# A change to a kernel

A Trainium2 kernel in raw Bass. Each change is traced through the code before it is run; then its result is given, and at the end why.

## The inputs

From the reference program:

~~~python
kernel_name = 'mk_hybrid_d1_jaxref_r8_fc5d6f'
~~~

The reference program's inputs, by name, type and shape:

~~~text
L0_attn_a_x: float32 [1, 2048, 128]
L0_attn_a_adaptive_scale: float32 [16]
L0_attn_a_Wq: float32 [1024, 128]
L0_attn_a_bq: float32 [1024]
L0_attn_a_Wk: float32 [1024, 128]
L0_attn_a_bk: float32 [1024]
L0_attn_a_Wv: float32 [1024, 128]
L0_attn_a_bv: float32 [1024]
L0_attn_a_Wo: float32 [128, 1024]
L0_attn_a_bo: float32 [128]
L0_attn_a_gamma: float32 [128]
L0_attn_a_beta: float32 [128]
L0_attn_b_w_aq: float32 [128, 8, 128]
L0_attn_b_w_ak: float32 [128, 8, 128]
L0_attn_b_w_av: float32 [128, 8, 128]
L0_attn_b_w_ao: float32 [8, 128, 128]
L0_ffn_W1: float32 [128, 512]
L0_ffn_b1: float32 [512]
L0_ffn_W2: float32 [512, 128]
L0_ffn_b2: float32 [128]
~~~

## The kernel

This version passes the check below. Parts that the changes do not touch are left out, as marked.

~~~python
from contextlib import ExitStack
import numpy as np
import concourse.bass as bass
from concourse import mybir
F32 = mybir.dt.float32
F32R = mybir.dt.float32r
F16 = mybir.dt.float16
I32 = mybir.dt.int32
ALU = mybir.AluOpType
ACT = mybir.ActivationFunctionType
X_AXIS = mybir.AxisListType.X
P = 128
T = 2048
D = 128
TILES = T // P
BLK = 512
BLOCKS = T // BLK
BT = BLK // P
EPS = 1e-5
HA, DA = 16, 64
SCALE_A = DA ** -0.5
ITER_A = HA // 2
UNITS_A = 2 * BLOCKS
STEPS_A = TILES // 2
G_A = UNITS_A * STEPS_A
SLOTS_A = 4
LAG_A = 3
PR_SLOTS = 3
HEAD_STEPS = (0, 4)
MOVES = 6
RINGS_A = 3
WV_AT = 2 * DA
WCOL = WV_AT + DA
V1_AT = 2
V2_AT = V1_AT + DA
VCOL = V2_AT + DA
HB, DB = 8, 128
V1B_AT = 2
V2B_AT = V1B_AT + DB
VB = V2B_AT + DB
ITER_B = HB // 2
UNITS_B = 2 * BLOCKS
MASKED = -65504.0
MASK_UNIT = 2.0 ** 15
LAG_B = 2
SLOTS_B = 4
PR_SLOTS_B = 3
INTER = 512
CH = INTER // P
SETTLE = [("y", 0), ("y", 1), ("y", 2), ("x", 0), ("x", 1), ("y", 3), ("x", 2), ("x", 3)]
SLOTS_LN = 8
LIFT = float(np.log(2.0 ** 8))
ROW_UNIT = 2.0 ** 15
LIFT_B = float(np.log(2.0 ** 4))
OUT_A = 3 * HB
SCALES_B = 3 * HB + 1
def steps_b(qb):
    return BT * (qb + 1)
G_B = 2 * sum(steps_b(q) for q in range(BLOCKS))
def ring_items_a(ul, step, first, last):
    hs, qb = divmod(ul, BLOCKS)
    ahead, at = (1, 2 * step + 4) if step < 6 else (2, 2 * step - 12)
    items = []
    if first and (ul, step) == (3, 3):
        items += [("total",)]
    if not (last and ul + ahead >= UNITS_A):
        items += [("max", ahead, at), ("max", ahead, at + 1)]
    if step == 6 and not (last and ul + 1 == UNITS_A):
        items += [("rows", 1)]
    if ((ul - 1) % UNITS_A) // BLOCKS == 1 and not (first and ul == 0):
        items += [("turned",)] if step == 3 else [("output",)] if step == 7 else []
    if not (last and hs == 1) and qb < 3 and step in HEAD_STEPS:
        part = HEAD_STEPS.index(step)
        items += [("project", 2 * qb + part)] if qb < 2 else [("values", part)]
    return items
def max_items_b(qb):
    return [(i, c) for i in range(BT) for c in range(qb + 1)]
PLAN_B = [
    ["2 2", "2", "2 T", "P O"],
    ["2 V", "2", "2 V", "2 2 2", "2 2", "T", "r2 3 P", "O"],
    ["3 3 3", "3", "3 3", "3", "3 3", "3 3 P T", "3", "3", "3 3", "P", "r3", "O"],
    ["0", "0 0", "P", "0", "P", "", "r0 1 T", "", "1 V", "1 P", "1", "1 1 1", "P", "", "1 V O", "r1"],
]
def plan_items_b():
    names = {"P": "project", "V": "values"}
    counts, items = {}, {}
    for qb, steps in enumerate(PLAN_B):
        for step, words in enumerate(steps):
            items[qb, step] = []
            for word in words.split():
                number = counts.get(word, 0)
                counts[word] = number + 1
                if word in names:
                    items[qb, step].append((names[word], number))
                elif word[0] == "r":
                    items[qb, step].append(("rows", int(word[1])))
                elif word == "T":
                    items[qb, step].append(("turned",))
                elif word == "O":
                    items[qb, step].append(("output",))
                else:
                    items[qb, step].append(("max", int(word), number))
    return items
SETTLED_STEPS = (7, 9)
ITEMS_OF_PLAN_B = plan_items_b()
def ring_items_b(ul, step, first, last):
    hs, qb = divmod(ul, BLOCKS)
    items = []
    for item in ITEMS_OF_PLAN_B[qb, step]:
        for_next = item[0] in ("project", "values") or item[0] in ("max", "rows") and item[1] < min(qb, 2)
        if for_next and last and hs == 1:
            continue
        if item[0] in ("turned", "output") and first and ul == 0:
            continue
        items.append(item)
    if last and ul == UNITS_B - 1 and step in SETTLED_STEPS:
        items.append(("settled", SETTLED_STEPS.index(step)))
    return items
def target_unit(ul, target):
    hs, qb = divmod(ul, BLOCKS)
    return (hs + (target < qb)) * BLOCKS + target
def count_items(items_of, units, steps_of, last=False):
    return sum(len(items_of(ul, s, False, last)) for ul in range(units) for s in range(steps_of(ul)))
RING_A = count_items(ring_items_a, UNITS_A, lambda ul: STEPS_A)
RING_A_LAST = count_items(ring_items_a, UNITS_A, lambda ul: STEPS_A, last=True)
# ... lines 126 to 135 left out
def number_items_a():
    table, n = {}, LEAD_A
    for it in range(ITER_A):
        for ul in range(UNITS_A):
            for step in range(STEPS_A):
                items = ring_items_a(ul, step, it == 0, it == ITER_A - 1)
                table[(it * UNITS_A + ul) * STEPS_A + step] = [(n + i, item) for i, item in enumerate(items)]
                n += len(items)
    assert n == END_A - 2
    return table
ITEMS_A = number_items_a()
def last_values_item(head):
    if head == 0:
        return VALUES_LEAD[1]
    return max(n for g in range((head - 1) * BLOCKS * STEPS_A, head * BLOCKS * STEPS_A)
               for n, item in ITEMS_A[g] if item[0] == "values")
PLACES_B = [(it, ul, step) for it in range(ITER_B) for ul in range(UNITS_B) for step in range(steps_b(ul % BLOCKS))]
def number_items_b():
    items_at, rows_of, values_of, n = {}, {0: ROWS_LEAD_B, 1: LEAD_B - 1}, {0: VALUES_AT[BLOCKS - 1]}, LEAD_B
    for g, (it, ul, step) in enumerate(PLACES_B):
        items_at[g] = []
        for item in ring_items_b(ul, step, it == 0, it == ITER_B - 1):
# ... lines 158 to 160 left out
            elif item[0] == "values":
# ... lines 162 to 164 left out
ITEMS_B, ROWS_OF_B, VALUES_OF_B, END_B = number_items_b()
# ... lines 166 to 174 left out
    it, ul, step = PLACES_B[g - delay]
    return [(it * 2 + ul // BLOCKS, n, item[1]) for n, item in ITEMS_B[g - delay] if item[0] == "project"]
def build(nc, x, adaptive_scale, Wq, bq, Wk, bk, Wv, bv, Wo, bo, gamma, beta,
          w_aq, w_ak, w_av, w_ao, W1, b1, W2, b2, rope_cos, rope_sin, out):
    ctx = ExitStack()
    with ctx:
# ... lines 181 to 189 left out
        VP = sb("VP", [P, 2, TILES, VCOL], F16)
        PAB = sb("PAB", [P, TILES * VB])
        PBUF = sb("PBUF", [P, 3 * 2 * BLK])
        WHB = sb("WHB", [P, HB, 3 * DB], F16)
        WLB = sb("WLB", [P, HB, 3 * DB], F16)
        wb_tmp = sb("wb_tmp", [P, 2, 3 * DB])
        swapped_b = sb("swapped_b", [P, 2, 2, DB], F16)
# ... lines 197 to 204 left out
        WOH = sb("WOH", [P, 8, D], F16)
        WOL = sb("WOL", [P, 8, D], F16)
        RAW = sb("RAW", [P, 4 * HA * DA])
# ... lines 208 to 210 left out
        HS = sb("HS", [P, BLOCKS, BLK], F16)
        LS = sb("LS", [P, BLOCKS, BLK], F16)
# ... lines 213 to 227 left out
        AB = sb("AB", [P, BT, DB])
# ... lines 229 to 254 left out
        KH16, KL16, QH16, QL16 = ([sb(f"{name}16_{i}", [P, T], F16) for i in range(2)]
# ... lines 256 to 262 left out
        wv_raw = RAW[:, HA * P:HA * P + HA * DA].rearrange("p (j c) -> p j c", c=P)
        wo_raw = RAW[:, HA * P + HA * DA:HA * P + 2 * HA * DA].rearrange("p (j c) -> p j c", c=P)
# ... lines 265 to 276 left out
        WQKB = RAW[:, 0:HB * 2 * DB].rearrange("p (h a c) -> p h a c", a=2, c=DB)
        WVB = RAW[:, HB * 2 * DB:HB * 3 * DB].rearrange("p (h c) -> p h c", c=DB)
# ... lines 279 to 281 left out
        VBS = PAB[:, :].bitcast(F16).rearrange("p (a t c) -> p a t c", a=2, c=VB)
# ... lines 283 to 296 left out
        ST = [pb(f"ST{i}", [P, 2 * BLK]) for i in range(2)]
        RING = [pb(f"RING{i}", [P, BLK]) for i in range(2)]
        OO = pb("OO", [P, 2 * BLK])
        O = [OO[:, 0:BLK], OO[:, BLK:2 * BLK]]
        RING3 = [RING[0], RING[1], O[1]]
        QUARTER = [ST[i // 2][:, (i % 2) * BLK:(i % 2 + 1) * BLK] for i in range(4)]
        SB = [QUARTER[0], QUARTER[1]]
        OB = [(O[0], QUARTER[2]), (O[1], QUARTER[2])]
# ... lines 305 to 348 left out
        parts_moved = [sem(f"parts_moved{i}") for i in range(BLOCKS)]
# ... lines 350 to 369 left out
        def phase(n):
            s = Phase()
            s.ring_put = sem(f"ring_put_{n}")
# ... lines 373 to 377 left out
            s.scores = sem(f"scores_{n}")
            s.exps = sem(f"exps_{n}")
# ... lines 380 to 383 left out
        sa, sbb = phase("a"), phase("b")
        def wait(eng, s, value):
            if not isinstance(value, int) or value > 0:
                eng.wait_ge(s, value)
        def move_queries(eng, hs, blk):
            q = slice(blk * BLK, (blk + 1) * BLK)
            high, low = HS[:, blk, :], LS[:, blk, :]
            for dst, src in ((QL16[hs][0:DA, q], high[0:DA, :]), (QL16[hs][DA:P, q], low[0:DA, :]),
                             (QH16[hs][DA:P, q], high[0:DA, :])):
                eng.dma_start(dst, src).then_inc(parts_moved[blk], 16)
        def move_keys(eng, hs, blk, moved):
            q = slice(blk * BLK, (blk + 1) * BLK)
            high, low = HS[:, blk, :], LS[:, blk, :]
            for dst, src in ((KH16[hs][0:DA, q], high[DA:P, :]), (KH16[hs][DA:P, q], high[DA:P, :]),
                             (KL16[hs][DA:P, q], low[DA:P, :])):
                eng.dma_start(dst, src).then_inc(moved[blk], 16)
        block = ctx.enter_context(nc.Block())
        @block.sync
        def _(sp):
# ... lines 403 to 405 left out
            sp.dma_start(wqk_raw[0:DA, :, :], Wq.rearrange("(h d) c -> d h c", d=DA)).then_inc(w_in, 16)
            sp.dma_start(wqk_raw[DA:P, :, :], Wk.rearrange("(h d) c -> d h c", d=DA)).then_inc(w_in, 16)
            sp.dma_start(braw[:, 0:DA], bq.rearrange("(h d) -> h d", d=DA)).then_inc(w_in, 16)
            sp.dma_start(braw[:, DA:P], bk.rearrange("(h d) -> h d", d=DA)).then_inc(w_in, 16)
# ... lines 410 to 420 left out
            wait(sp, wt_put, 8)
# ... lines 422 to 431 left out
            for g in range(ITER_A * G_A):
                head = g // STEPS_A // BLOCKS
                for n, item in ITEMS_A[g]:
                    if item[0] == "project":
                        sp.wait_ge(sa.ring_taken, n + 1)
                        wait(sp, sa.scores, head * BLOCKS * STEPS_A)
                        move_keys(sp, (head + 1) % 2, item[1], parts_moved)
                        move_queries(sp, (head + 1) % 2, item[1])
            wait(sp, sa.ring_taken, END_A)
# ... lines 441 to 444 left out
            for b in range(BLOCKS):
                wait(sp, x_ready, BLOCKS + b + 1)
                sp.dma_start(oout[:, b * BT:(b + 1) * BT, :], X[:, b * BT:(b + 1) * BT, :]).then_inc(out_done, 16)
            wait(sp, out_done, 16 * BLOCKS)
        @block.gpsimd
        def _(pool):
# ... lines 451 to 470 left out
            for i in range(2):
                ins = pool.memset(KL16[i][0:BT, :], ROW_UNIT)
            ins.then_inc(consts, 1)
            pool.memset(VP[:, :, :, 0:V1_AT], 1.0).then_inc(ones_set, 1)
            for i in range(4):
                pool.wait_ge(wh_ready, i + 1)
                pool.tensor_tensor(WL[:, i * 4:i * 4 + 4, 0:P], w_scaled[:, i * 4:i * 4 + 4, :],
                                   WH[:, i * 4:i * 4 + 4, 0:P], ALU.subtract).then_inc(wl_ready, 1)
# ... lines 479 to 483 left out
            def p_low(step, g):
                pool.wait_ge(sa.exps, g + 1)
                wait(pool, sa.pv, g - SLOTS_A + 1)
                s = step % SLOTS_A
                pool.tensor_tensor(PB[:, s, :], PRA[g % PR_SLOTS], PA[:, s, :], ALU.subtract
# ... lines 489 to 495 left out
            for g in range(ITER_A * G_A):
                u, step = divmod(g, STEPS_A)
                p_low(step, g)
            def scale_weights_b(head):
                pool.wait_ge(b_scaled, 1)
                pool.tensor_tensor(wb_tmp[:, head % 2, 0:2 * DB].rearrange("p (a c) -> p a c", c=DB),
                                   WQKB[:, head, :, :],
                                   b_up[:, 2 * head:2 * head + 2].unsqueeze(2).broadcast_to((P, 2, DB)), ALU.mult)
                at = 2 * HB + head
                pool.tensor_tensor(wb_tmp[:, head % 2, 2 * DB:3 * DB], WVB[:, head, :],
                                   b_up[:, at:at + 1].broadcast_to((P, DB)), ALU.mult).then_inc(wb_put, 1)
            def low_weights_b(head):
                pool.wait_ge(wb_high, head + 1)
                pool.tensor_tensor(WLB[:, head, :], wb_tmp[:, head % 2, :], WHB[:, head, :], ALU.subtract
# ... lines 510 to 524 left out
            half = DB // 2
            pool.wait_ge(wb_low, 1)
            for part, src in enumerate((WHB, WLB)):
                two = src[:, 0, 0:2 * DB].rearrange("p (a c) -> p a c", c=DB)
                pool.tensor_copy(swapped_b[:, part, :, 0:half], two[:, :, half:DB])
                pool.tensor_copy(swapped_b[:, part, :, half:DB], two[:, :, 0:half]).then_inc(swapped_ready, 1)
# ... lines 531 to 535 left out
            def low_b(hs, j, index, f):
                q = slice(j // 2 * BLK, (j // 2 + 1) * BLK)
                high, low = ((QH16, QL16), (KH16, KL16))[j % 2]
                pool.wait_ge(sbb.high_ready, index + 1)
                pool.tensor_tensor(low[hs][:, q], f, high[hs][:, q], ALU.subtract
# ... lines 541 to 548 left out
            pool.memset(VBS[:, :, :, 0:V1B_AT], 1.0).then_inc(ones_set, 1)
            for g, (it, ul, step) in enumerate(PLACES_B):
                c0 = max(0, step - BT * (ul % BLOCKS)) * P
                pool.wait_ge(sbb.exps, g + 1)
                wait(pool, sbb.pv, g - SLOTS_B + 1)
                pool.tensor_tensor(PAL[:, g % SLOTS_B, c0:BLK], PRB[g % PR_SLOTS_B][:, c0:BLK],
                                   PAH[:, g % SLOTS_B, c0:BLK], ALU.subtract).then_inc(p_low_ready_b, 1)
# ... lines 556 to 567 left out
        def _(act):
# ... lines 569 to 591 left out
            for half in range(2):
                act.activation(PAB[:, half * 8 * P:(half + 1) * 8 * P].rearrange("p (h c) -> p h c", c=P),
                               wqk_raw[:, half * 8:half * 8 + 8, :], ACT.Square, scale=16.0).then_inc(squared, 1)
# ... lines 595 to 597 left out
            def high_block(n, bank):
                act.wait_ge(xnt_put, n + 1)
                q = slice(n % BLOCKS * BLK, (n % BLOCKS + 1) * BLK)
# ... lines 601 to 612 left out
            for i in range(2):
                act.wait_ge(wt_put, 4 + i + 1)
                act.activation(WH[:, i * 8:(i + 1) * 8, WV_AT:WCOL], QUARTER[i].rearrange("p (a c) -> p a c", c=DA),
# ... lines 616 to 621 left out
            for i in range(3):
                part = slice(i * 8 * DB, (i + 1) * 8 * DB)
# ... lines 624 to 627 left out
            for g in range(ITER_A * G_A):
                u, step = divmod(g, STEPS_A)
                wait(act, p_low_ready, g - PR_SLOTS + 1)
                act.wait_ge(sa.scores, g + 1)
                head = u // BLOCKS
                scale = exp_scale[:, head:head + 1]
                act.activation(PRA[g % PR_SLOTS], ST[step % 2][:, :], ACT.Exp, scale=scale)
                wait(act, sa.pv, g - SLOTS_A + 1)
                act.activation(PA[:, step % SLOTS_A, :], ST[step % 2][:, :], ACT.Exp, scale=scale
                               ).then_inc(sa.exps, 1)
# ... lines 638 to 640 left out
            def relu(r, b, j):
                n = (r * BLOCKS + b) * CH + j
                act.wait_ge(hid_put, n + 1)
                wait(act, ffn_put, r * BLOCKS + b - 1)
# ... lines 645 to 687 left out
            def high_part_b(hs, j, index, scores_before, f):
                act.wait_ge(sbb.rope_summed, index + 1)
                wait(act, sbb.scores, scores_before)
                q = slice(j // 2 * BLK, (j // 2 + 1) * BLK)
                high = (QH16, KH16)[j % 2]
                act.activation(high[hs][:, q], f, ACT.Copy).then_inc(sbb.high_ready, 1)
            def values_high_b(hs, part, bank, item):
                act.wait_ge(sbb.ring_put, item + 1)
                act.activation(VBS[:, hs, part * BT:(part + 1) * BT, V1B_AT:V2B_AT],
                               bank[:, :].rearrange("p (t c) -> p t c", c=DB), ACT.Copy).then_inc(vb_high, 1)
# ... lines 698 to 723 left out
            for g, (it, ul, step) in enumerate(PLACES_B):
                hs, qb = divmod(ul, BLOCKS)
# ... lines 726 to 728 left out
                wait(act, p_low_ready_b, g - PR_SLOTS_B + 1)
                act.wait_ge(sbb.scores, g + 1)
                act.activation(PRB[g % PR_SLOTS_B][:, c0:BLK], SB[g % 2][:, c0:BLK], ACT.Exp, scale=scale)
                wait(act, sbb.pv, g - SLOTS_B + 1)
                act.activation(PAH[:, g % SLOTS_B, c0:BLK], SB[g % 2][:, c0:BLK], ACT.Exp, scale=scale
                               ).then_inc(sbb.exps, 1)
# ... lines 735 to 756 left out
        def _(dve):
# ... lines 758 to 769 left out
            def normalise(n, b, src=X, signal=xn_ready):
# ... lines 771 to 774 left out
                for i in range(BT):
                    ins = dve.tensor_scalar(XN[:, b * BT + i, :], src[:, b * BT + i, :], meanvar[:, slot, i, 0:1],
                                            rstd[:, slot, i:i + 1], ALU.subtract, ALU.mult)
# ... lines 778 to 780 left out
            for i in range(2):
                dve.memset(KL16[i][0:DA, :], 0.0)
                ins = dve.memset(QH16[i][0:DA, :], 0.0)
# ... lines 784 to 804 left out
            def bound_heads():
# ... lines 806 to 809 left out
                dve.tensor_tensor(biases[0:DA, :], RING[1][0:DA, 0:HA], score0[0:DA, :], ALU.mult)
                link(dve.tensor_copy(biases[DA:P, :], RING[1][DA:P, 0:HA]))
# ... lines 812 to 815 left out
                for _ in range(2):
                    link(dve.tensor_tensor(qk_sums[0:DA, :], qk_sums[0:DA, :], score0[0:DA, :], ALU.mult))
                dve.tensor_tensor(qk_parts[0:DA, 0, :], qk_sums[0:DA, :], bias_squares[0:DA, :], ALU.add
                                  ).then_inc(qk_summed, 1)
                dve.tensor_tensor(qk_parts[DA:P, 1, :], qk_sums[DA:P, :], bias_squares[DA:P, :], ALU.add
                                  ).then_inc(qk_summed, 1)
            def scale_heads():
# ... lines 823 to 835 left out
                dve.tensor_tensor(QKB[0:DA, :], biases[0:DA, :], qk_up[0:DA, 0, :], ALU.mult)
                link(dve.tensor_tensor(QKB[DA:P, :], biases[DA:P, :], qk_up[DA:P, 1, :], ALU.mult))
# ... lines 838 to 850 left out
            def low_block(count, b, bank):
                dve.wait_ge(xh_ready, count)
                q = slice(b * BLK, (b + 1) * BLK)
                dve.tensor_tensor(XL[:, q], bank[:, :], XH[:, q], ALU.subtract).then_inc(xnt_ready, 1)
            scale_heads()
            for i in range(4):
                dve.wait_ge(wt_put, i + 1)
                dve.tensor_tensor(w_scaled[:, i * 4:i * 4 + 4, :].rearrange("p h (a c) -> p h a c", c=DA),
                                  QUARTER[i].rearrange("p (h a c) -> p h a c", a=2, c=DA),
                                  qk_table[:, i * 4:i * 4 + 4, :].unsqueeze(3).broadcast_to((P, 4, 2, DA)),
                                  ALU.mult).then_inc(wt_dve, 1)
            power_of_two()
            def take_projected_a(head, blk, bank, item):
                dve.wait_ge(sa.ring_put, item + 1)
                if head > 0:
                    dve.wait_ge(keys_lead[blk], 3 * 16)
                    dve.wait_ge(parts_moved[blk], (head * MOVES - 3) * 16)
                bias = QKB[:, head:head + 1]
                link(dve.tensor_scalar(HS[:, blk, :], bank[:, :], bias, None, ALU.add))
                dve.scalar_tensor_tensor(LS[:, blk, :], bank[:, :], bias, HS[:, blk, :],
                                         ALU.add, ALU.subtract).then_inc(sa.ring_taken, 1)
            def take_values_a(hs, half, bank, item):
                dve.wait_ge(sa.ring_put, item + 1)
                vp = VP[:, hs, half * 8:half * 8 + 8, :]
                vf = bank[:, :].rearrange("p (t c) -> p t c", c=DA)
                link(dve.tensor_copy(vp[:, :, V1_AT:V2_AT], vf))
                dve.tensor_tensor(vp[:, :, V2_AT:VCOL], vf, vp[:, :, V1_AT:V2_AT], ALU.subtract
                                  ).then_inc(sa.ring_taken, 1)
            def take_max(s, bank, item, qt, c, width, chunks, last, unit):
                dve.wait_ge(s.ring_put, item + 1)
                dve.reduce_max(maxes[:, qt, c:c + 1], bank[:, 0:width], X_AXIS).then_inc(s.ring_taken, 1)
                if last:
                    dve.wait_ge(s.ring_taken, item + 1)
                    dve.tensor_reduce(negmax[:, :], maxes[:, :, 0:chunks], X_AXIS, ALU.max, negate=True
                                      ).then_inc(s.max_ready, 1)
                    dve.wait_ge(s.max_ready, unit + 1)
            def take_max_a(bank, item, i, unit):
                dve.wait_ge(sa.ring_put, item + 1)
                dve.reduce_max(maxes[:, i // BLOCKS, i % BLOCKS:i % BLOCKS + 1], bank[:, :], X_AXIS
                               ).then_inc(sa.ring_taken, 1)
                if i == 15:
                    dve.wait_ge(sa.ring_taken, item + 1)
                    dve.tensor_reduce(negmax[:, :], maxes[:, :, :], X_AXIS, ALU.max, negate=True
                                      ).then_inc(sa.max_ready, 1)
                    dve.wait_ge(sa.max_ready, unit + 1)
            def take_rows(s, bank, item, dst, lift):
                dve.wait_ge(s.ring_put, item + 1)
# ... lines 898 to 900 left out
            def take_turned(s, bank, item):
                dve.wait_ge(s.ring_put, item + 1)
                link(dve.tensor_copy(ATH[:, :], bank[:, :]))
                dve.tensor_tensor(ATL[:, :], bank[:, :], ATH[:, :], ALU.subtract).then_inc(s.ring_taken, 1)
            def take_turned_b(bank, item, head):
                dve.wait_ge(sbb.ring_put, item + 1)
                at = 2 * HB + head
                dve.tensor_scalar(AT[:, :], bank[:, :], b_down[:, at:at + 1], None, ALU.mult
                                  ).then_inc(sbb.ring_taken, 1)
            def sum_squares_b(i):
                dve.wait_ge(b_squared, i + 1)
                src = PBUF[:, i * 8 * DB:(i + 1) * 8 * DB].rearrange("p (h c) -> p h c", c=DB)
# ... lines 913 to 916 left out
            def split_wo():
                dve.wait_ge(wo_high, 1)
                dve.scalar_tensor_tensor(WOL[:, :, :], WoT, b_up[:, OUT_A:OUT_A + 1], WOH[:, :, :], ALU.mult,
                                         ALU.subtract).then_inc(wo_low, 1)
            def bound_heads_b(bank, item):
                dve.wait_ge(sa.ring_put, item + 1)
# ... lines 923 to 927 left out
            def scale_heads_b(part):
# ... lines 929 to 931 left out
                elif part == 1:
                    dve.tensor_scalar(b_up[:, :].bitcast(I32), b_exp[:, :].bitcast(I32), -1.0, float(199 << 23),
                                      ALU.mult, ALU.add)
                elif part == 2:
                    link(dve.tensor_scalar(b_down[:, :].bitcast(I32), b_exp[:, :].bitcast(I32), 1.0,
                                           float(55 << 23), ALU.mult, ALU.add))
                elif part == 3:
                    down = b_down[:, 0:2 * HB].rearrange("p (h a) -> p h a", a=2)
                    dve.scalar_tensor_tensor(exp_scale_b[:, :], down[:, :, 0], 1.0 / DB, down[:, :, 1], ALU.mult,
                                             ALU.mult)
                else:
                    up = b_up[:, 0:2 * HB].rearrange("p (h a) -> p h a", a=2)
                    dve.scalar_tensor_tensor(lifts_b[:, :], up[:, :, 0], LIFT_B * DB, up[:, :, 1], ALU.mult,
                                             ALU.mult).then_inc(b_scaled, 1)
            def take_output_a(bank, item, qb):
                dve.wait_ge(sa.ring_put, item + 1)
# ... lines 948 to 950 left out
            def take_output(s, bank, item, acc, qb):
                dve.wait_ge(s.ring_put, item + 1)
# ... lines 953 to 955 left out
            def normalise_a(ul, units_done):
                hs, qb = divmod(ul, BLOCKS)
                dve.wait_ge(sa.pv, units_done * STEPS_A)
                o = O[0][:, 0:BT * V2_AT].rearrange("p (q c) -> p q c", c=V2_AT)
                link(dve.reciprocal(rden[:, :], o[:, :, 0]))
                dve.tensor_tensor(A2[:, qb * BT:(qb + 1) * BT, hs * DA:(hs + 1) * DA], o[:, :, V1_AT:V2_AT],
                                  rden[:, :].unsqueeze(2).broadcast_to((P, BT, DA)), ALU.mult
# ... lines 963 to 965 left out
            for blk in range(2):
                take_projected_a(0, blk, RING3[blk % 3], blk)
                low_block(3 + blk, 2 + blk, O[blk])
            for blk in range(2, BLOCKS):
                take_projected_a(0, blk, RING3[blk % 3], blk)
            for i in range(2):
                dve.wait_ge(wv_high, i + 1)
                dve.scalar_tensor_tensor(WL[:, i * 8:(i + 1) * 8, WV_AT:WCOL],
                                         QUARTER[i].rearrange("p (a c) -> p a c", c=DA), vup[:, 0:1],
                                         WH[:, i * 8:(i + 1) * 8, WV_AT:WCOL], ALU.mult, ALU.subtract
                                         ).then_inc(wv_ready, 1)
            dve.wait_ge(consts, 4)
            for c in range(BLOCKS):
                for qt in range(BT):
                    n = BLOCKS + c * BT + qt
                    take_max_a(RING3[n % 3], n, qt * BLOCKS + c, 0)
# ... lines 982 to 985 left out
            take_rows(sa, RING3[ROWS_LEAD % 3], ROWS_LEAD, QH16[0][0:BT, 0:BLK], lifts[0:BT, 0:1])
            for half in range(2):
                n = VALUES_LEAD[half]
                take_values_a(0, half, RING3[n % 3], n)
                for i in (2 * half, 2 * half + 1):
                    n = MAX_LEAD[i]
                    take_max_a(RING3[n % 3], n, i, 1)
            dve.wait_ge(xbo, 2)
            for g in range(ITER_A * G_A):
                u, step = divmod(g, STEPS_A)
                head, qb = divmod(u, BLOCKS)
                if step == LAG_A and u:
                    normalise_a((u - 1) % UNITS_A, u)
# ... lines 999 to 1008 left out
                for n, item in ITEMS_A[g]:
                    bank = RING3[n % 3]
                    if item[0] == "total":
                        bound_heads_b(bank, n)
                    elif item[0] == "max":
                        take_max_a(bank, n, item[2], u + item[1])
                    elif item[0] == "rows":
                        nhead, nqb = divmod(u + 1, BLOCKS)
                        take_rows(sa, bank, n, QH16[nhead % 2][0:BT, nqb * BLK:(nqb + 1) * BLK],
                                  lifts[0:BT, nhead:nhead + 1])
                    elif item[0] == "project":
                        take_projected_a(head + 1, item[1], bank, n)
                    elif item[0] == "values":
                        take_values_a((head + 1) % 2, item[1], bank, n)
                    elif item[0] == "turned":
# ... lines 1024 to 1042 left out
            normalise_a(UNITS_A - 1, ITER_A * UNITS_A)
            settle(3)
            take_turned(sa, RING3[(END_A - 2) % 3], END_A - 2)
            settle(4)
            scale_and_shift(BLOCKS + 3)
            take_output_a(RING3[(END_A - 1) % 3], END_A - 1, BLOCKS - 1)
# ... lines 1049 to 1061 left out
            def take_projected_b(j, bank, item, index):
                dve.wait_ge(sbb.ring_put, item + 1)
                wait(dve, sbb.operands_ready, index - 1)
                s, r = j % 2, bank
                q = slice(j // 2 * BLK, (j // 2 + 1) * BLK)
                half = DB // 2
                dve.tensor_tensor(F[:, s, :], r[:, :], COS[:, q], ALU.mult)
                dve.tensor_tensor(SWAP[0:half, s, :], r[half:P, :], SIN[0:half, q], ALU.mult)
                dve.tensor_tensor(SWAP[half:P, s, :], r[0:half, :], SIN[half:P, q], ALU.mult
                                  ).then_inc(sbb.ring_taken, 1)
            def normalise_b(ul, steps_done):
                dve.wait_ge(sbb.pv, steps_done)
                three, fourth = OB[ul % 2]
                o = three[:, 0:3 * V2B_AT].rearrange("p (a c) -> p a c", c=V2B_AT)
                dve.reciprocal(rden[:, 0:3], o[:, :, 0])
                link(dve.reciprocal(rden[:, 3:4], fourth[:, 0:1]))
                dve.tensor_scalar(AB[:, 3, :], fourth[:, V1B_AT:V2B_AT], rden[:, 3:4], None, ALU.mult
                                  ).then_inc(sbb.fourth_taken, 1)
                dve.tensor_tensor(AB[:, 0:3, :], o[:, :, V1B_AT:V2B_AT],
                                  rden[:, 0:3].unsqueeze(2).broadcast_to((P, 3, DB)), ALU.mult
                                  ).then_inc(sbb.o_taken, 1)
            def take_values_b(hs, part, bank, item, count):
                dve.wait_ge(vb_high, count)
                v = VBS[:, hs, part * BT:(part + 1) * BT, :]
                dve.tensor_tensor(v[:, :, V2B_AT:VB], bank[:, :].rearrange("p (t c) -> p t c", c=DB),
                                  v[:, :, V1B_AT:V2B_AT], ALU.subtract).then_inc(sbb.ring_taken, 1)
            def settle_ffn(b):
                take_ffn(0, b)
                dve.wait_ge(x_ready, b + 1)
                dve.wait_ge(var_ready, 3 * BLOCKS + b)
                statistics(3 * BLOCKS + b, b, X)
                scale_and_shift(3 * BLOCKS + b)
            def take_block_b(b):
                for i in range(2):
                    j, item = 2 * b + i, PROJECT_AT[b] + 2 * i
                    q = slice(b * BLK, (b + 1) * BLK)
                    dve.wait_ge(sbb.ring_put, item + 1)
                    wait(dve, sbb.operands_ready, j - 3)
                    dve.tensor_tensor(F_LEAD[j % 4], RING3B[item % 3][:, :], COS[:, q], ALU.mult
                                      ).then_inc(sbb.ring_taken, 1)
                    dve.wait_ge(sbb.ring_put, item + 2)
# ... lines 1103 to 1128 left out
            for i, (qt, c) in enumerate(max_items_b(1)):
                n = ROWS_LEAD_B + 1 + i
                take_max(sbb, RING3B[n % 3], n, qt, c, BLK if c < 1 else (qt + 1) * P, 2, i == 2 * BT - 1, 1)
# ... lines 1132 to 1135 left out
            def take_settled(b, bank, item):
                dve.wait_ge(sbb.ring_put, item + 1)
                dve.tensor_copy(XNT[:, b * BLK:(b + 1) * BLK], bank[:, :]).then_inc(sbb.ring_taken, 1)
            for g, (it, ul, step) in enumerate(PLACES_B):
                hs, qb = divmod(ul, BLOCKS)
# ... lines 1141 to 1150 left out
                for n, item in ITEMS_B[g]:
# ... lines 1152 to 1158 left out
                    elif item[0] == "rows":
                        h = head + (item[1] < qb)
                        take_rows(sbb, bank, n, MROW[0:BT, item[1] % 2, :], lifts_b[0:BT, h:h + 1])
                    elif item[0] == "project":
                        take_projected_b(item[1], bank, n, (head + 1) * 2 * BLOCKS + item[1])
                    elif item[0] == "values":
                        take_values_b(1 - hs, item[1], bank, n, (head + 1) * BLOCKS + item[1] + 1)
                    elif item[0] == "turned":
                        take_turned_b(bank, n, head if qb else head - 1)
                    elif item[0] == "settled":
# ... lines 1169 to 1184 left out
        def _(pe):
# ... lines 1186 to 1192 left out
            for i in range(8):
# ... lines 1194 to 1210 left out
                at = (i if i < 4 else i % 2) * 4
                for j in range(4):
                    ins = pe.transpose(bank[:, j * P:(j + 1) * P], src[:, at + j, :], ident[:, :])
                ins.then_inc(wt_put, 1)
            def claim(s, item):
                wait(pe, s.ring_taken, item - 2)
            def claim_a(item):
                wait(pe, sa.ring_taken, item - RINGS_A + 1)
            def project_a(blk, item, head):
                claim_a(item)
                pe.wait_ge(wl_ready, head // 4 + 1)
                q = slice(blk * BLK, (blk + 1) * BLK)
                bank = RING3[item % 3]
                pe.matmul(bank[:, :], WH[:, head, 0:P], XH[:, q], start=True, stop=False)
                pe.matmul(bank[:, :], WL[:, head, 0:P], XH[:, q], start=False, stop=False)
                pe.matmul(bank[:, :], WH[:, head, 0:P], XL[:, q], start=False, stop=True).then_inc(sa.ring_put, 1)
            def values_a(half, item, head):
                claim_a(item)
                pe.wait_ge(wv_ready, head // 8 + 1)
                wh, wl = WH[:, head, WV_AT:WCOL], WL[:, head, WV_AT:WCOL]
                for t in range(8):
                    m = slice((half * 8 + t) * P, (half * 8 + t + 1) * P)
                    bank = RING3[item % 3][:, t * DA:(t + 1) * DA]
# ... lines 1234 to 1236 left out
                ins.then_inc(sa.ring_put, 1)
            def max_a(unit, i, item):
                head, qb = divmod(unit, BLOCKS)
                if i == 0 and (head > 0 and qb == 0 or unit == 1):
                    for moved in parts_moved:
                        pe.wait_ge(moved, (head * MOVES + 3) * 16)
                claim_a(item)
                qt, c = divmod(i, BLOCKS)
                at = qb * BLK + qt * P
                pe.matmul(RING3[item % 3][:, :], QL16[head % 2][:, at:at + P], KH16[head % 2][:, c * BLK:(c + 1) * BLK],
                          start=True, stop=True).then_inc(sa.ring_put, 1)
            def rows_a(item, unit):
                claim_a(item)
                pe.wait_ge(sa.max_ready, unit + 1)
                pe.transpose(RING3[item % 3][0:BT, 0:P], negmax[:, :], ident[:, :]).then_inc(sa.ring_put, 1)
            def total_b(item):
                claim_a(item)
                pe.wait_ge(b_summed, 4)
                pe.matmul(RING3[item % 3][:, 0:SCALES_B], ones_f[:, :], b_sums[:, :], start=True, stop=True
                          ).then_inc(sa.ring_put, 1)
            def rows(s, bank, item, unit):
                claim(s, item)
                pe.wait_ge(s.max_ready, unit + 1)
                pe.transpose(bank[0:BT, 0:P], negmax[:, :], ident[:, :]).then_inc(s.ring_put, 1)
            def turned(s, bank, item, src, units_done):
# ... lines 1262 to 1266 left out
                ins.then_inc(s.ring_put, 1)
            def output(s, bank, item, w, turned_item):
# ... lines 1269 to 1272 left out
                ins.then_inc(s.ring_put, 1)
# ... lines 1274 to 1284 left out
            for c in range(BLOCKS):
                pe.wait_ge(keys_lead[c], 3 * 16)
                if c == 0:
                    pe.wait_ge(parts_moved[0], 3 * 16)
                for qt in range(BT):
                    max_a(0, qt * BLOCKS + c, BLOCKS + c * BT + qt)
# ... lines 1291 to 1300 left out
            pe.wait_ge(ones_set, 1)
            def pv_a(g, j):
                u, step = divmod(g, STEPS_A)
                if j == 0:
                    pe.wait_ge(p_low_ready, g + 1)
                m = 2 * step + j
                v = VP[:, (u // BLOCKS) % 2, m, :]
                if m == 0:
                    wait(pe, a2_ready, u)
                for qt in range(BT):
                    at = j * BLK + qt * P
                    high, low = PA[:, step % SLOTS_A, at:at + P], PB[:, step % SLOTS_A, at:at + P]
                    o = O[0][:, qt * V2_AT:(qt + 1) * V2_AT]
                    pe.matmul(o, high, v[:, 0:V2_AT], start=(m == 0 and qt == 0), stop=False, skip_group_check=True)
                    pe.matmul(o[:, V1_AT:V2_AT], high, v[:, V2_AT:VCOL], start=False, stop=False,
                              skip_group_check=True)
                    ins = pe.matmul(o, low, v[:, 0:V2_AT], start=False, stop=(m == TILES - 1),
                                    skip_group_check=True)
                if j == 1:
                    ins.then_inc(sa.pv, 1)
            def output_a(item, turned_item, pair):
                claim_a(item)
                pe.wait_ge(sa.ring_taken, turned_item + 1)
                pe.wait_ge(wo_low, 1)
                high, low = WOH[:, pair, :], WOL[:, pair, :]
                for i in range(BT):
                    o, q = RING3[item % 3][:, i * D:(i + 1) * D], slice(i * P, (i + 1) * P)
                    pe.matmul(o, ATH[:, q], high, start=True, stop=False)
                    pe.matmul(o, ATH[:, q], low, start=False, stop=False)
                    ins = pe.matmul(o, ATL[:, q], high, start=False, stop=True)
                ins.then_inc(sa.ring_put, 1)
            def turned_a(item, qb, units_done):
                claim_a(item)
                pe.wait_ge(a2_ready, units_done)
                for i in range(BT):
                    ins = pe.transpose(RING3[item % 3][:, i * P:(i + 1) * P], A2[:, qb * BT + i, :], ident[:, :])
                ins.then_inc(sa.ring_put, 1)
            def scores_a(g):
                u, step = divmod(g, STEPS_A)
                head, qb = divmod(u, BLOCKS)
                hs = head % 2
                q = slice(qb * BLK, (qb + 1) * BLK)
                wait(pe, sa.exps, g - 1)
                for j in range(2):
                    keys = slice((2 * step + j) * P, (2 * step + j + 1) * P)
                    tile = ST[step % 2][:, j * BLK:(j + 1) * BLK]
                    pe.matmul(tile, KH16[hs][:, keys], QL16[hs][:, q], start=True, stop=False)
                    ins = pe.matmul(tile, KL16[hs][:, keys], QH16[hs][:, q], start=False, stop=True)
                ins.then_inc(sa.scores, 1)
            rows_item, turned_item = ROWS_LEAD, None
            def ring_item_a(n, item, u):
                nonlocal rows_item, turned_item
                head, qb = divmod(u, BLOCKS)
                if item[0] == "total":
                    total_b(n)
                elif item[0] == "max":
                    max_a(u + item[1], item[2], n)
                elif item[0] == "rows":
                    rows_a(n, u + 1)
                    rows_item = n
                elif item[0] == "project":
                    project_a(item[1], n, head + 1)
                elif item[0] == "values":
                    values_a(item[1], n, head + 1)
                elif item[0] == "turned":
                    turned_a(n, (qb - 1) % BLOCKS, u)
                    turned_item = n
                else:
                    output_a(n, turned_item, (u - 1) // UNITS_A)
            for g in range(ITER_A * G_A):
                u, step = divmod(g, STEPS_A)
                head, qb = divmod(u, BLOCKS)
                if step == 0:
                    pe.wait_ge(sa.ring_taken, rows_item + 1)
                if g != 1:
                    scores_a(g)
                if g == 0:
                    scores_a(1)
                    for half in range(2):
                        values_a(half, VALUES_LEAD[half], 0)
                        for i in (2 * half, 2 * half + 1):
                            max_a(1, i, MAX_LEAD[i])
                items = ITEMS_A[g]
                before = sum(item[0] == "max" for n, item in items)
                for n, item in items[:before]:
                    ring_item_a(n, item, u)
                if g >= LAG_A:
                    if step == LAG_A and qb == 0:
                        pe.wait_ge(sa.ring_taken, last_values_item(head) + 1)
                    pv_a(g - LAG_A, 0)
                    for n, item in items[before:before + 1]:
                        ring_item_a(n, item, u)
                    pv_a(g - LAG_A, 1)
                    before += 1
                for n, item in items[before:]:
                    ring_item_a(n, item, u)
            for g in range(ITER_A * G_A - LAG_A, ITER_A * G_A):
                for j in range(2):
                    pv_a(g, j)
            turned_a(END_A - 2, BLOCKS - 1, ITER_A * UNITS_A)
            output_a(END_A - 1, END_A - 2, ITER_A - 1)
            pe.wait_ge(sa.ring_taken, END_A)
            def hidden_part(r, b, j):
                wait(pe, hid_ready, (r * BLOCKS + b - 1) * CH + j + 1)
# ... lines 1405 to 1410 left out
            def turn_x(n):
                pe.wait_ge(xn_ready, n + 1)
                wait(pe, xnt_ready, n)
                turn_block(n, n % BLOCKS, O[0])
            def ffn_out(r, b):
                wait(pe, x_ready, r * BLOCKS + b)
# ... lines 1417 to 1433 left out
            def project_b(j, bank, item, head):
                claim(sbb, item)
                pe.wait_ge(wb_low, head + 1)
                q = slice(j // 2 * BLK, (j // 2 + 1) * BLK)
                w = slice(j % 2 * DB, (j % 2 + 1) * DB)
                pe.matmul(bank[:, :], WHB[:, head, w], XH[:, q], start=True, stop=False)
                pe.matmul(bank[:, :], WLB[:, head, w], XH[:, q], start=False, stop=False)
                pe.matmul(bank[:, :], WHB[:, head, w], XL[:, q], start=False, stop=True).then_inc(sbb.ring_put, 1)
            def values_b(part, bank, item, head):
                claim(sbb, item)
                pe.wait_ge(wb_low, head + 1)
                wh, wl = WHB[:, head, 2 * DB:3 * DB], WLB[:, head, 2 * DB:3 * DB]
                for t in range(BT):
                    m = slice((part * BT + t) * P, (part * BT + t + 1) * P)
                    v = bank[:, t * DB:(t + 1) * DB]
# ... lines 1449 to 1451 left out
                ins.then_inc(sbb.ring_put, 1)
            def max_b(hs, qb, i, c, bank, item, head):
# ... lines 1454 to 1457 left out
                at = qb * BLK + i * P
                if c == qb:
                    pe.matmul(bank[:, i * P:(i + 1) * P], mask_ident[:, :], later_keys[:, :], start=True, stop=True)
                pe.matmul(bank[:, 0:width], QH16[hs][:, at:at + P], KH16[hs][:, c * BLK:c * BLK + width],
                          start=(c < qb), stop=True, skip_group_check=True).then_inc(sbb.ring_put, 1)
# ... lines 1463 to 1465 left out
            def project_lead(b):
                pe.wait_ge(xnt_ready, 2 * BLOCKS + b + 1)
                q = slice(b * BLK, (b + 1) * BLK)
                for i in range(2):
# ... lines 1470 to 1473 left out
                    high, low = swapped_b[:, 0, i, :], swapped_b[:, 1, i, :]
                    pe.matmul(bank[:, :], high, XH[:, q], start=True, stop=False)
                    pe.matmul(bank[:, :], low, XH[:, q], start=False, stop=False)
                    pe.matmul(bank[:, :], high, XL[:, q], start=False, stop=True).then_inc(sbb.ring_put, 1)
# ... lines 1478 to 1501 left out
            def scores_b(g):
                it, ul, step = PLACES_B[g]
                hs, qb = divmod(ul, BLOCKS)
                if step == 0:
                    pe.wait_ge(sbb.ring_taken, ROWS_OF_B[it * UNITS_B + ul] + 1)
                wait(pe, sbb.exps, g - 1)
                keys = slice(step * P, (step + 1) * P)
                c0 = max(0, step - BT * qb) * P
                q = slice(qb * BLK + c0, (qb + 1) * BLK)
                tile = SB[g % 2][:, c0:BLK]
                pe.matmul(tile, row_units[:, :], MROW[:, qb % 2, c0:BLK], start=True, stop=False,
                          skip_group_check=True)
                if step >= BT * qb:
                    pe.matmul(SB[g % 2][:, c0:c0 + P], mask_ident[:, :], later_keys_t[:, :], start=False,
                              stop=False, skip_group_check=True)
                pe.matmul(tile, KH16[hs][:, keys], QH16[hs][:, q], start=False, stop=False, skip_group_check=True)
                pe.matmul(tile, KL16[hs][:, keys], QH16[hs][:, q], start=False, stop=False, skip_group_check=True)
                pe.matmul(tile, KH16[hs][:, keys], QL16[hs][:, q], start=False, stop=True, skip_group_check=True
                          ).then_inc(sbb.scores, 1)
            def pv_b(g, half):
                it, ul, step = PLACES_B[g]
                hs, qb = divmod(ul, BLOCKS)
                if half == 0:
                    if step == 0:
                        pe.wait_ge(sbb.ring_taken, VALUES_OF_B[it * 2 + hs] + 1)
                        wait(pe, sbb.o_taken, it * UNITS_B + ul - 1)
                    pe.wait_ge(p_low_ready_b, g + 1)
                v = VBS[:, hs, step, :]
                for qt in range(max(2 * half, step - BT * qb), 2 * half + 2):
                    if step == 0 and qt == 3:
                        wait(pe, sbb.fourth_taken, it * UNITS_B + ul)
                    bank, at = (OB[ul % 2][0], qt * V2B_AT) if qt < 3 else (OB[ul % 2][1], 0)
                    o = bank[:, at:at + V2B_AT]
                    tile = slice(qt * P, (qt + 1) * P)
                    high, low = PAH[:, g % SLOTS_B, tile], PAL[:, g % SLOTS_B, tile]
                    pe.matmul(o, high, v[:, 0:V2B_AT], start=(step == 0 and qt in (0, 3)), stop=False,
                              skip_group_check=True)
                    pe.matmul(o[:, V1B_AT:V2B_AT], high, v[:, V2B_AT:VB], start=False, stop=False,
                              skip_group_check=True)
                    ins = pe.matmul(o, low, v[:, 0:V2B_AT], start=False, stop=(step == BT * qb + qt),
                                    skip_group_check=True)
                if half == 1:
                    ins.then_inc(sbb.pv, 1)
            def settled_b(item, b):
                claim(sbb, item)
                pe.wait_ge(xn_ready, 3 * BLOCKS + b + 1)
                for i in range(BT):
                    ins = pe.transpose(RING3B[item % 3][:, i * P:(i + 1) * P], XN[:, b * BT + i, :], ident[:, :])
                ins.then_inc(sbb.ring_put, 1)
            turned_item_b = None
            def ring_item_b(n, item, it, ul):
                nonlocal turned_item_b
                hs, qb = divmod(ul, BLOCKS)
# ... lines 1555 to 1560 left out
                elif item[0] == "rows":
                    rows(sbb, bank, n, it * UNITS_B + target_unit(ul, item[1]))
                elif item[0] == "project":
                    project_b(item[1], bank, n, head + 1)
                elif item[0] == "values":
                    values_b(item[1], bank, n, head + 1)
                elif item[0] == "turned":
                    turned(sbb, bank, n, AB, it * UNITS_B + ul)
                    turned_item_b = n
                elif item[0] == "settled":
# ... lines 1571 to 1573 left out
            for g, (it, ul, step) in enumerate(PLACES_B):
                if g == 0:
                    scores_b(0)
                    scores_b(1)
                    for i, (qt, c) in enumerate(max_items_b(1)):
                        n = ROWS_LEAD_B + 1 + i
                        max_b(0, 1, qt, c, RING3B[n % 3], n, 0)
                    rows(sbb, RING3B[(LEAD_B - 1) % 3], LEAD_B - 1, 1)
                elif g > 1:
                    scores_b(g)
                items = ITEMS_B[g]
                late = sum(item[0] in ("turned", "output") for n, item in items)
                early = items[:len(items) - late]
# ... lines 1587 to 1594 left out
                for n, item in early[2:] + items[len(early):]:
                    ring_item_b(n, item, it, ul)
            for g in range(len(PLACES_B) - LAG_B, len(PLACES_B)):
                for half in range(2):
                    pv_b(g, half)
# ... lines 1600 to 1611 left out
            for b in range(2, BLOCKS):
                pe.wait_ge(xn_ready, 3 * BLOCKS + b + 1)
                wait(pe, xnt_ready, 3 * BLOCKS + b - 2)
# ... lines 1615 to 1618 left out
def rope_tables():
    half = DB // 2
    freqs = np.power(np.float32(10000.0), -np.arange(half, dtype=np.float32) / np.float32(half)).astype(np.float32)
# ... lines 1622 to 1642 left out
~~~

## The check

Each version is built for the chip and then run in the instruction-level simulator with its race detector on. The run must end, and the outputs must be finite and agree with the reference within bounds. A version can fail by a data race, a semaphore race, a deadlock, NaN or inf, wrong values, a read of memory that it has not written, or a refusal by the build. The simulator fills memory that was never written with NaN and refuses most reads of bytes that still belong to an earlier tile.

## Change 1, to the kernel above

~~~diff
--- before.py
+++ after.py
@@ -26,7 +26,7 @@
 SLOTS_A = 4
 LAG_A = 3
 PR_SLOTS = 3
-HEAD_STEPS = (0, 4)
+HEAD_STEPS = (1, 5)
 MOVES = 6
 RINGS_A = 3
 WV_AT = 2 * DA
@@ -59,12 +59,12 @@
 G_B = 2 * sum(steps_b(q) for q in range(BLOCKS))
 def ring_items_a(ul, step, first, last):
     hs, qb = divmod(ul, BLOCKS)
-    ahead, at = (1, 2 * step + 4) if step < 6 else (2, 2 * step - 12)
+    ahead, at = (1, 2 * step + 4) if step < 6 else (2, 0)
     items = []
     if first and (ul, step) == (3, 3):
         items += [("total",)]
-    if not (last and ul + ahead >= UNITS_A):
-        items += [("max", ahead, at), ("max", ahead, at + 1)]
+    if step % 2 == 0 and not (last and ul + ahead >= UNITS_A):
+        items += [("max", ahead, at + i) for i in range(4)]
     if step == 6 and not (last and ul + 1 == UNITS_A):
         items += [("rows", 1)]
     if ((ul - 1) % UNITS_A) // BLOCKS == 1 and not (first and ul == 0):
@@ -1347,6 +1347,43 @@
                     pe.matmul(tile, KH16[hs][:, keys], QL16[hs][:, q], start=True, stop=False)
                     ins = pe.matmul(tile, KL16[hs][:, keys], QH16[hs][:, q], start=False, stop=True)
                 ins.then_inc(sa.scores, 1)
+            def scores_beside_maxima_a(g, maxima):
+                u, step = divmod(g, STEPS_A)
+                head, qb = divmod(u, BLOCKS)
+                hs = head % 2
+                q = slice(qb * BLK, (qb + 1) * BLK)
+                keys = [slice((2 * step + j) * P, (2 * step + j + 1) * P) for j in range(2)]
+                tiles = [ST[step % 2][:, j * BLK:(j + 1) * BLK] for j in range(2)]
+                lower, upper = slice(0, DA), slice(DA, P)
+                def maximum(item, i, unit, queries, half):
+                    mhead, mqb = divmod(unit, BLOCKS)
+                    qt, c = divmod(i, BLOCKS)
+                    at = mqb * BLK + qt * P
+                    claim_a(item)
+                    pe.matmul(RING3[item % 3][:, :], queries[mhead % 2][half, at:at + P],
+                              KH16[mhead % 2][half, c * BLK:(c + 1) * BLK], start=True, stop=True
+                              ).then_inc(sa.ring_put, 1)
+                def score(j, half, weights, moving, **flags):
+                    return pe.matmul(tiles[j], weights[hs][half, keys[j]], moving[hs][half, q],
+                                     skip_group_check=True, **flags)
+                (m0, (_, ahead, i0)), (m1, (_, _, i1)), (m2, (_, _, i2)), (m3, (_, _, i3)) = maxima
+                unit = u + ahead
+                if i0 == 0 and unit % BLOCKS == 0:
+                    for moved in parts_moved:
+                        pe.wait_ge(moved, (unit // BLOCKS * MOVES + 3) * 16)
+                maximum(m0, i0, unit, QL16, lower)
+                wait(pe, sa.exps, g - 1)
+                score(1, upper, KH16, QL16, start=True, stop=False)
+                score(0, lower, KH16, QL16, start=True, stop=False)
+                score(1, upper, KL16, QH16, start=False, stop=False)
+                score(0, lower, KL16, QH16, start=False, stop=False)
+                maximum(m1, i1, unit, QH16, upper)
+                score(1, lower, KH16, QL16, start=False, stop=False)
+                maximum(m2, i2, unit, QH16, upper)
+                score(1, lower, KL16, QH16, start=False, stop=True)
+                score(0, upper, KH16, QL16, start=False, stop=False)
+                score(0, upper, KL16, QH16, start=False, stop=True).then_inc(sa.scores, 1)
+                maximum(m3, i3, unit, QL16, lower)
             rows_item, turned_item = ROWS_LEAD, None
             def ring_item_a(n, item, u):
                 nonlocal rows_item, turned_item
@@ -1372,7 +1409,11 @@
                 head, qb = divmod(u, BLOCKS)
                 if step == 0:
                     pe.wait_ge(sa.ring_taken, rows_item + 1)
-                if g != 1:
+                items = ITEMS_A[g]
+                beside = g > 0 and items and items[0][1][0] == "max"
+                if beside:
+                    scores_beside_maxima_a(g, items[:4])
+                elif g != 1:
                     scores_a(g)
                 if g == 0:
                     scores_a(1)
@@ -1380,9 +1421,8 @@
                         values_a(half, VALUES_LEAD[half], 0)
                         for i in (2 * half, 2 * half + 1):
                             max_a(1, i, MAX_LEAD[i])
-                items = ITEMS_A[g]
                 before = sum(item[0] == "max" for n, item in items)
-                for n, item in items[:before]:
+                for n, item in items[4 if beside else 0:before]:
                     ring_item_a(n, item, u)
                 if g >= LAG_A:
                     if step == LAG_A and qb == 0:
~~~

### Trace

1. The hunks, in order.
 - `HEAD_STEPS` goes from (0, 4) to (1, 5): projection and value items move to odd steps.
 - `ring_items_a` now gives four `max` items on each even step instead of two on every step; at step 6, `at` is 0.
 - New `scores_beside_maxima_a`: each score product splits into contraction halves (partitions 0-63 and 64-127) writing the two banks of `ST[step % 2]`. Four maxima go into `RING3` banks, reading `QL16`/`QH16` and `KH16` by halves. Semaphores: `parts_moved`, `sa.exps`, `sa.ring_taken`, `sa.ring_put`, `sa.scores`.
 - The main PE loop takes that path when `beside`, then skips the first four items.

2. Item numbering. Per unit the old rule gave 8×2 = 16 maxima; the new one gives 4×4 = 16. Step 0 gives 4..7, step 2 gives 8..11, step 4 gives 12..15, all for u+1; step 6 gives 0..3 for u+2. `MAX_LEAD` covers 0..3 of unit 1, so step 0 continues at 4. In the last iteration ul = 7 emits none and ul = 6 omits step 6, which drops 4 in step 6 and 12 in ul = 7; the old rule dropped the same. Counts are unchanged, so `assert n == END_A - 2` can hold as before. The definitions of the lead constants are left out.

3. Do PE and DVE agree on the order? Both iterate `ITEMS_A[g]`. At step 6 the list is four maxima, then `rows`; PE issues m0..m3 in `scores_beside_maxima_a`, then `before` = 4 leaves `items[4:4]` empty, and `rows` goes between the two `pv_a` calls. On odd steps `before` = 0. ("total",) falls at (3, 3), an odd step, so it never precedes maxima. In the last iteration ul = 6, step 6 holds only `rows`, so `beside` is false and `scores_a` runs. At g = 0 `beside` is false and all four go through `max_a`; g = 1 is odd, and `scores_a(1)` was issued at g = 0. Every score is issued exactly once.

4. Is `negmax` right at `rows`? Item i = 15 of unit u+1 comes at step 4, so the DVE's `tensor_reduce` into `negmax` precedes step 6, and the DVE waits on `max_ready` before overwriting `maxes` with u+2's items. The next write of `negmax` is at step 4 of the next unit, after PE has waited at step 0 for `rows_item + 1`.

5. Do the scores still sum to the same thing? Tile 1 gets upper KH·QL, upper KL·QH, lower KH·QL, lower KL·QH; tile 0 gets the two lowers, then the two uppers. Each holds all 128 partitions of both products. `start=True` is on the first write only, and the tiles are separate 2 KiB banks (512 fp32 each), so neither start clears the other's bits. The Trainium skill's PSUM page says later matmuls add where the bit is set, and the bits belong to PSUM, not to the row tile.

6. Do the maxima keep their meaning? `move_queries` puts high queries in `QL16[0:DA]` and `QH16[DA:P]`; `move_keys` puts high keys in both halves of `KH16`. Thus (lower, `QL16`) and (upper, `QH16`) both compute high·high. The former maximum added low query × high key, a term about 2^-11 in size. The value only shifts the exponent of a row; all keys of that row share the shift, and it cancels in `normalise_a`. The exponential is lifted by 2^8 against an fp16 limit near 2^16, so a small underestimate does not overflow.

7. Are those halves written before the read? Unit 4 is first touched at u = 2, step 6, with (1·6+3)·16 = 144 on each `parts_moved`. Each block gets 3 query moves for head 0 and 6 per later head: 9 moves × 16 = 144. The last projection of the next head is at qb = 1, step 5, so SP's waits (`sa.ring_taken`, `sa.scores` ≥ head·32) are met well before; no cycle. Units 2 and 3 rely on the wait in `max_a(1, 0, ...)` and the lead wait on `keys_lead`. Unit 8 uses 240, which is 15 moves.

8. Can a write overlap the new `QH16` read? `take_rows` writes partitions 0..3 only; the maxima read 64..127. Moves into buffer (head+1)%2 wait for all scores of head-1, and that head's last maxima are earlier PE items already taken by the DVE. `take_projected_a` at blk waits for `keys_lead` and for (head·6−3)·16 on `parts_moved`, which together drain `HS`/`LS` reads.

9. Deadlock inside the new function: m3 claims `ring_taken` ≥ m3−2, meaning m1 taken. The DVE needs only `ring_put` of m0, m1. `wait(pe, sa.exps, g - 1)` needs exponentials of g−2, whose slot needs pv of g−6; all were issued earlier. `normalise_a` at step 3 needs pv of u·8, issued by step 2. PE at step 3 has no maxima ahead of `pv_a`, which waits on `a2_ready` u. Nothing waits on later PE work in printed lines; DVE lines 999 to 1008 are left out.

10. Row tiles in one bank. The PSUM page warns that two row tiles of TensorE must not write one bank × quadrant together. Number the matmuls 1..12. Bank ST1: 2 and 4 upper, 7 and 9 lower. Bank ST0: 3 and 5 lower, 10 and 11 upper. Is 7 able to overlap 4? Number 7 shares rows 0-63 with 5 and must follow it. The TensorE page says matmuls start and end in program order, so 4 has ended no later than 5. If `exps` blocks, pairs (2,3), (4,5), (6,7) run together and 4 just precedes 7; otherwise 1 delays the lower half and the gap widens. For ST0, 10 follows 8 on the upper rows, and 5 ended before 6 did.

11. Ring banks: m0..m3 use consecutive n%3. m0 and m3 share a bank, but m3's claim requires m1, hence m0, taken. m1, m2 and m3 meet only ST matmuls of other banks. After m3, `pv_a` uses all 128 rows and cannot run beside it.

12. Signal and legality. `sa.scores` is on number 11, last of the scores; 9 in ST1 ends earlier by program order. Both operands of each half start at partition 0 or 64, 64 rows, fp16, 128 columns of weights and 512 moving: a legal row-tile position.

13. Forecast: no definite fault. The riskiest access is number 7 on ST1 right after number 4 from the other row tile; `maximum(m1, i1, unit, QH16, upper)` and the preceding lower score separate them, with in-order completion. The residual risk is a bank conflict there. A pass is expected.

Verdict before the run: it passes the check (chance of passing: 77 in 100).

### Result

The version failed with a data race.

~~~text
PsumBankConflict: PSUM bank conflict (core 0): PE WRITE(ST0) and the earlier PE WRITE(ST0) both use PSUM bank 1, partitions 0-31, and nothing orders them: the earlier instruction is PE instruction #159 and engine PE is only synchronized with PE instructions through #152. PSUM collision: two Tensor Engine matmuls from different row tiles (stationary operands at SBUF partitions 64 and 0, tiling mode 64x128) write the same PSUM bank quadrant (partitions 0-127 and 0-127) without ordering. The PE array runs different row tiles of one tiling mode concurrently; on trn2 this is NRT error 1004 (PSUM_COLLISION) at 4 or more fp32 columns per matmul and silently wrong sums at 1-2 columns.
Prior Instruction I-13635 :  PE Matmult out=[dt.float32@ST0_set+512:[[1024, 128], [1, 512]]] in=[dt.float16@QH16_0_set+131072:[[2048, 64], [1, 512]], dt.float16@KL16_0_set+131712:[[2048, 64], [1, 128]]] start_tensor_calc=False stop_tensor_calc=False tile_size=(64, 128) tile_position=(64, 0) 
Current Instruction I-13639 :  PE Matmult out=[dt.float32@ST0_set+512:[[1024, 128], [1, 512]]] in=[dt.float16@QL16_0_set:[[2048, 64], [1, 512]], dt.float16@KH16_0_set+640:[[2048, 64], [1, 128]]] start_tensor_calc=False stop_tensor_calc=False tile_size=(64, 128) tile_position=(0, 0) 
~~~

## Trying a fix

Step 10 names this pair: earlier write #159, KL16 by QH16 from partition 64 into ST0+512, then KH16 by QL16 from partition 0. PE is synchronized only through #152. A completion semaphore waited before the lower half, also covering the mirrored ST0+0 pair, must replace program order.

~~~diff
--- before.py
+++ after.py
@@ -383,4 +383,5 @@
             return s
         sa, sbb = phase("a"), phase("b")
+        halves_put = sem("halves_put")
         def wait(eng, s, value):
             if not isinstance(value, int) or value > 0:
@@ -1348,5 +1349,7 @@
                     ins = pe.matmul(tile, KL16[hs][:, keys], QH16[hs][:, q], start=False, stop=True)
                 ins.then_inc(sa.scores, 1)
+            halves_count = 0
             def scores_beside_maxima_a(g, maxima):
+                nonlocal halves_count
                 u, step = divmod(g, STEPS_A)
                 head, qb = divmod(u, BLOCKS)
@@ -1376,7 +1379,9 @@
                 score(1, upper, KH16, QL16, start=True, stop=False)
                 score(0, lower, KH16, QL16, start=True, stop=False)
-                score(1, upper, KL16, QH16, start=False, stop=False)
-                score(0, lower, KL16, QH16, start=False, stop=False)
+                score(1, upper, KL16, QH16, start=False, stop=False).then_inc(halves_put, 1)
+                score(0, lower, KL16, QH16, start=False, stop=False).then_inc(halves_put, 1)
                 maximum(m1, i1, unit, QH16, upper)
+                halves_count += 2
+                pe.wait_ge(halves_put, halves_count)
                 score(1, lower, KH16, QL16, start=False, stop=False)
                 maximum(m2, i2, unit, QH16, upper)
~~~

Both first halves must complete before either score bank changes row tile, so the reported pair and its mirror are ordered. The wait counts only earlier PE increments, and the next call's increments follow it, so neither a deadlock nor a semaphore race should arise. Reuse of ST0 on later steps is ordered through sa.exps, and ring reuse by its claims. The remaining risks are one more semaphore and a hidden fault in data values. Chance of passing: 85 in 100.

The patched version passed the check.

The check passes with the two increments and the wait, so it accepts that order; no run tested either increment alone, and the patched version was not run on a chip. The patch cures both row-tile pairs. It gives up queuing number 7 before 4 and 5 complete; number 5's increment is needed only by number 10, so that part of the wait comes earlier than it must. `maximum(m1, ...)` may still overlap number 7.

## Why change 1 failed

The PSUM page of the Trainium skill decides it: different row tiles may not write one bank at the same time, and software must synchronise them. Before the change `scores_a` used all 128 rows for each product, so no score came from a smaller row tile.

Whether a chip collides is unclear: real overlap raises error 1004, but matmuls start and complete in program order, which does not settle whether the two intervening matmuls separate these writes.

The trace in hindsight. Step 10 went wrong. It asked the right question, "Is 7 able to overlap 4?", and cited the right warning, then accepted queue order as the synchronisation. The absence, between numbers 4 and 7, of any wait or explicit drain that covers the completion of number 4 would have shown the fault before the run. Number 10 after number 5, on the other bank, breaks the same rule; the failing run stopped before testing it, and the patched version orders it too.

Step 10 also calls the two banks ST1 and ST0; both are halves of `ST[step % 2]`.

Steps 9 and 11 misread the claim: `item - RINGS_A + 1` for m3 asks for `ring_taken` of m0 + 1, so m0 is taken, not m1. Their conclusions survive, since m0 is the item sharing m3's bank. Step 13 rests on step 10's closure. Step 2 miscounts the last iteration: the new rule drops 4 maxima in ul = 6 and 16, not 12, in ul = 7. The old rule dropped the same 20, so its conclusion that the counts are unchanged stands.

To carry over. When matmuls from different row tiles of one tiling mode write the same quadrant of one PSUM bank, whether they accumulate or not, look for a semaphore wait or an explicit drain before the later write that covers the completion of the earlier one. Program order on the Tensor engine does not meet that rule in the check.
